# A change to a kernel

A Trainium2 kernel in Tile for eight cores. Each change is traced through the code before it is run; then its result is given, and at the end why.

## The inputs

From the reference program:

~~~python
kernel_name = 'mk_conv_preact_d1_conv_nchw768_r2_e411df'
_drawn_inputs = setup_float32
def setup_float32(seed: int=0):
    np.random.seed(seed)
    _w = jnp.asarray
    def _rec_inputs():
        import jax
        import jax.numpy as jnp
        _gk = jax.random.key(0)
        x = -0.0002221 + 1 * jax.random.normal(jax.random.fold_in(_gk, 1), (32, 384, 32, 32), jnp.float32)
        return x
    x = _rec_inputs()
    def _L0_conv_setup():
        import jax, jax.numpy as jnp
        import numpy as np
        DIM = 384
        HEADS = 12
        B, C, H, W = (32, DIM, 32, 32)
        key = jax.random.key(0)
        k1, k2, k3, k4 = jax.random.split(key, 4)
        x = jax.random.normal(k1, (B, C, H, W), dtype=jnp.float32)
        scale = 1.0 / np.sqrt(DIM)
        qkv_w = jax.random.normal(k2, (DIM, DIM), dtype=jnp.float32) * scale
        temp = jnp.ones((HEADS, 1), dtype=jnp.float32)
        out_w = jax.random.normal(k3, (DIM, DIM), dtype=jnp.float32) * scale
        out_b = jax.random.normal(k4, (DIM,), dtype=jnp.float32) * 0.01
        return {'x': x, 'qkv_w': qkv_w, 'temp': temp, 'out_w': out_w, 'out_b': out_b}
    _L0_conv_all = _L0_conv_setup()
    _L0_conv_in = {k: v for k, v in _L0_conv_all.items() if k in ('qkv_w', 'temp', 'out_w', 'out_b')}
    del _L0_conv_all
    return {'x': x, 'L0_conv_qkv_w': _L0_conv_in['qkv_w'], 'L0_conv_temp': _L0_conv_in['temp'], 'L0_conv_out_w': _L0_conv_in['out_w'], 'L0_conv_out_b': _L0_conv_in['out_b']}
def setup_float32(seed=0):
    import zlib
    import numpy as np
    out = dict(_drawn_inputs(seed))
    spreads = {'L0_conv_temp': (1.0, 0.6)}
    factors = {'L0_conv_out_b': 6.263}
    for name, (base, spread) in spreads.items():
        noise = np.random.default_rng([zlib.crc32(name.encode()), seed]).standard_normal(out[name].shape)
        drawn = base * np.exp(spread * noise) if base else spread * noise
        out[name] = jnp.asarray(drawn.astype(out[name].dtype))
    for name, factor in factors.items():
        out[name] = (out[name] * factor).astype(out[name].dtype)
    return out
def setup_inputs():
    return {k: jnp.asarray(v).astype(jnp.bfloat16) for k, v in setup_float32(0).items()}
~~~

## The kernel

This version passes the check below.

~~~python
from contextlib import ExitStack
from concourse import mybir
from concourse.libnrt import PhysicalAddress, get_dma_mask_from_physical, logical_to_physical_core_id
BF = mybir.dt.bfloat16
F32 = mybir.dt.float32
I32 = mybir.dt.int32
ET = mybir.EngineType
ALU = mybir.AluOpType
ACTF = mybir.ActivationFunctionType
AX = mybir.AxisListType
NB = 4
NLAND = 2
NWARM = 11
NPRE = 2
PIECES = [[[(0, 1), (1, 3)], [(0, 2), (2, 3)]]] * 2 + [[[(0, 3)], [(0, 2), (2, 3)]]] * (NB - 3) + [[[(0, 3)], [(0, 3)]]]
SEM = {}
for _b in range(NB):
    for _u in range(2):
        for _k, _ in PIECES[_b][_u]:
            for _s in range(7):
                SEM[_b, _s, _u, _k] = len(SEM)
FREE = len(SEM)
def input_shard_spec():
    return {"x": (("core_a", "core_b", "hbm"), None, None, None)}
def _route(src, dst, node):
    return PhysicalAddress.from_phys(dst, node_id=node), get_dma_mask_from_physical(src, dst)
def kernel(tc, ins, outs):
    nc = tc.nc
    V, A, T, P = nc.vector, nc.scalar, nc.tensor, nc.gpsimd
    out = outs[0]
    o4 = out.rearrange("b (p k) (u v) w -> b u p k (v w)", k=3, u=2)
    x = ins["x"].rearrange("b (p k) h w -> b p k (h w)", k=3)
    with ExitStack() as es:
        cp = es.enter_context(tc.sbuf_pool(name="const", bufs=1))
        sb = es.enter_context(tc.sbuf_pool(name="sb", bufs=2))
        s1 = es.enter_context(tc.sbuf_pool(name="s1", bufs=1))
        ps = es.enter_context(tc.psum_pool(name="ps", bufs=1))
        def big(tag="e"):
            return ps.tile([128, 512], F32, tag=tag, name=tag, bufs=3)
        def small(shape, dt):
            return ps.tile(shape, dt, tag="sm", name="sm", bufs=2)
        xt = [cp.tile([128, 3, 1024], BF, name=f"x{b}") for b in range(NB)]
        land = [[cp.tile([128, 2, 1536], BF, name=f"land{r}_{s}") for s in range(7)] for r in range(NLAND)]
        qn = cp.tile([128, 3, 384], BF, name="qn")
        on = cp.tile([128, 3, 384], BF, name="on")
        tb = cp.tile([128, 12], BF, name="tb")
        bb = cp.tile([128, 3], BF, name="bb")
        for k in range(3):
            for u in range(2):
                nc.sync.dma_start(out=xt[0][:, k, u * 512:u * 512 + 512], in_=x[0, :, k, u * 512:u * 512 + 512])
        nc.sync.dma_start(out=qn[:], in_=ins["L0_conv_qkv_w"].rearrange("(j p) c -> p j c", p=128))
        nc.sync.dma_start(out=on[:], in_=ins["L0_conv_out_w"].rearrange("(p k) c -> p k c", k=3))
        nc.sync.dma_start(out=tb[:], in_=ins["L0_conv_temp"].rearrange("h o -> (h o)").partition_broadcast(128))
        nc.sync.dma_start(out=bb[:], in_=ins["L0_conv_out_b"].rearrange("(p k) -> p k", k=3))
        for b in range(1, NB):
            nc.sync.dma_start(out=xt[b][:], in_=x[b])
        ident = cp.tile([128, 128], BF, name="ident")
        G = cp.tile([128, 128], F32, name="G")
        Gd = cp.tile([128, 128], F32, name="Gd")
        Ga = cp.tile([128, 128], F32, name="Ga")
        msk = cp.tile([128, 3, 12], F32, name="msk")
        msk2 = cp.tile([128, 2, 12], F32, name="msk2")
        E = cp.tile([128, 384], BF, name="E")
        ones = cp.tile([128, 128], BF, name="ones")
        wrm = cp.tile([128, 512], BF, name="wrm")
        eps5 = cp.tile([128, 2], F32, name="eps5")
        eps8 = cp.tile([128, 24], F32, name="eps8")
        zero = cp.tile([1, 128], BF, name="zero")
        mhalf = cp.tile([128, 1], F32, name="mhalf")
        scr = cp.tile([128, 1], F32, name="scr")
        piTs = [cp.tile([128, 1024], BF, name=f"piT{i}") for i in range(2)]
        V.memset(wrm[:].bitcast(F32), 0.5)
        V.memset(scr[:], 1.0)
        V.memset(eps5[:, 0:1], 0.0)
        V.memset(eps5[:, 1:2], 1e-5)
        V.memset(eps8[:], 1e-8)
        V.memset(mhalf[:], -0.5)
        V.memset(ones[:], 1.0)
        V.memset(zero[:], 0.0)
        for t in piTs:
            V.memset(t[:].bitcast(F32), 0.0)
        ND = 2176.0 / 3072.0
        def band(t, pattern, mult, width):
            P.affine_select(out=t, in_=t, compare_op=ALU.is_ge, fill=0.0, base=0, pattern=pattern, channel_multiplier=mult)
            P.affine_select(out=t, in_=t, compare_op=ALU.is_ge, fill=0.0, base=width - 1,
                            pattern=[[-s, n] for s, n in pattern], channel_multiplier=-mult)
        P.memset(ident[:], 1.0)
        band(ident[:], [[-1, 128]], 1, 1)
        P.memset(G[:], 0.25)
        band(G[:].rearrange("p (g f) -> p g f", f=4), [[-4, 32], [0, 4]], 1, 4)
        P.tensor_scalar(out=Gd[:], in0=G[:], scalar1=ND, scalar2=None, op0=ALU.mult)
        P.tensor_scalar(out=Ga[:], in0=G[:], scalar1=1.0 / 3072.0, scalar2=None, op0=ALU.mult)
        P.memset(msk[:], 1.0)
        band(msk[:], [[128, 3], [-32, 12]], 1, 32)
        def late_consts():
            P.memset(msk2[:], 1.0)
            band(msk2[:].rearrange("p a (j h) -> p (a j) h", h=4), [[0, 6], [-32, 4]], 1, 32)
            P.memset(E[:], 1.0)
            band(E[:], [[1, 384]], -32, 32)
        bias = cp.tile([128, 3], F32, name="bias")
        maskt = cp.tile([128, 3, 12], F32, name="maskt")
        w1T = cp.tile([128, 3, 384], BF, name="w1T")
        w2T = cp.tile([128, 3, 3, 128], BF, name="w2T")
        cc = es.enter_context(tc.collective(replica_groups=[list(range(8))],
                                            shared_outs=[t[:] for lr in land for t in lr],
                                            sems=FREE + NB - NLAND))
        def warm(n, rhs=None):
            if n:
                pd = big()
                for _ in range(n):
                    T.matmul(pd[:], lhsT=wrm[:, :128], rhs=wrm[:] if rhs is None else rhs, start=True, stop=True)
        def bn(b, st, pieces, lo, hi):
            for n in range(lo, hi):
                k, a, e = pieces[n]
                V.bn_stats(out=st[:, n], in_=xt[b][:, k, a:e])
        FULL = [(k, u * 512, u * 512 + 512) for k in range(3) for u in range(2)]
        PART = [(0, 0, 512), (1, 0, 512), (1, 512, 640), (2, 0, 512), (2, 512, 1024)]
        def fold(b, st, pg):
            mv = sb.tile([128, 2], F32, name="mv")
            nm = sb.tile([128, 1], F32, name="nm")
            ve = sb.tile([128, 1], F32, name="ve")
            rs = sb.tile([128, 1], F32, name="rs")
            mh = sb.tile([128, 2], BF, name="mh")
            gs = sb.tile([128, 2], F32, name="gs")
            wp = sb.tile([128, 3, 384], BF, name="wp")
            def aggr():
                V.bn_aggr(out=mv[:], in_=st[:, 0:6 if b else 5])
            def ex2():
                V.scalar_tensor_tensor(out=mv[:, 1:2], in0=mv[:, 0:1], scalar=mv[:, 0:1], in1=mv[:, 1:2],
                                       op0=ALU.mult, op1=ALU.add)
            def group():
                if b:
                    T.matmul(pg[:], lhsT=G[:], rhs=eps5[:], start=True, stop=False)
                T.matmul(pg[:], lhsT=(G if b else Gd)[:], rhs=mv[:], start=False, stop=True)
            def evac():
                V.tensor_scalar(out=nm[:], in0=pg[:, 0:1], scalar1=pg[:, 0:1], scalar2=-1.0, op0=ALU.mult, op1=ALU.mult)
            def msq():
                V.tensor_copy(gs[:], pg[:])
            def var():
                V.tensor_scalar(out=ve[:], in0=nm[:], scalar1=pg[:, 1:2], scalar2=1e-5, op0=ALU.add, op1=ALU.max)
                P.tensor_tensor(out=rs[:], in0=ve[:], in1=mhalf[:], op=ALU.pow)
            def mhi():
                V.tensor_copy(mh[:, 0:1], gs[:, 0:1])
            def mlo():
                V.tensor_tensor(out=mh[:, 1:2], in0=gs[:, 0:1], in1=mh[:, 0:1], op=ALU.subtract)
            def scale():
                for k in range(3):
                    V.tensor_scalar(out=wp[:, k], in0=w1T[:, k], scalar1=rs[:], scalar2=None, op0=ALU.mult)
            return (wp, mh), [aggr, ex2, group, evac, msq, var, mhi, mlo, scale]
        def stats0():
            xb = xt[0]
            pg = small([128, 2], F32)
            st = sb.tile([128, 6, 6], F32, name="st")
            sa = sb.tile([128, 2, 2], F32, name="sa")
            ja = s1.tile([128, 512], BF, name="ja")
            for n, (k, a, e) in enumerate([(0, 512, 1024), (1, 640, 1024)]):
                A.activation(out=ja[:, :e - a], in_=xb[:, k, a:e], func=ACTF.Identity, accum_out=sa[:, n, 0:1])
                A.activation(out=ja[:, :e - a], in_=xb[:, k, a:e], func=ACTF.Square, accum_out=sa[:, n, 1:2])
            T.matmul(pg[:], lhsT=G[:], rhs=eps5[:], start=True, stop=False)
            for n in range(2):
                T.matmul(pg[:], lhsT=Ga[:], rhs=sa[:, n], start=False, stop=False)
            def w1tr(k):
                pt = big("em"[k % 2])[:].bitcast(BF)
                for j in range(3):
                    T.transpose(pt[:, j * 128:(j + 1) * 128], qn[:, j, k:384:3], ident[:])
                A.copy(w1T[:, k], pt[:, :384])
            w1tr(0)
            bn(0, st, PART, 0, 5)
            res, steps = fold(0, st, pg)
            for f in steps[:3]:
                f()
            w1tr(1)
            w1tr(2)
            for f in steps[3:7]:
                f()
            late_consts()
            V.tensor_copy(bias[:], bb[:])
            V.tensor_copy(maskt[:, 0], tb[:])
            steps[7]()
            for j in (2, 1, 0):
                V.tensor_tensor(out=maskt[:, j], in0=msk[:, j], in1=maskt[:, 0], op=ALU.mult)
            steps[8]()
            for j in range(3):
                pt = big("em"[j % 2])[:].bitcast(BF)
                for k in range(3):
                    T.transpose(pt[:, k * 128:(k + 1) * 128], on[:, k, j * 128:(j + 1) * 128], ident[:])
                A.mul(w2T[:, j].rearrange("p k m -> p (k m)"), pt[:, :384], -1.0)
            warm(NPRE)
            return res
        def sample(b, wp, mh, fill, more):
            xb = xt[b]
            if more:
                st1 = sb.tile([128, 6, 6], F32, name="st")
            nbn = iter(range(6))
            def stat(n=1):
                for _ in range(n if more else 0):
                    i = next(nbn)
                    bn(b + 1, st1, FULL, i, i + 1)
            w = sb.tile([128, 3, 1024], BF, name="w")
            wq = sb.tile([128, 3, 1024], BF, name="wq")
            wqT = sb.tile([128, 3, 8, 128], BF, name="wqT")
            nrm = sb.tile([128, 3, 2], F32, name="nrm")
            inv = sb.tile([128, 3], F32, name="inv")
            Bm = sb.tile([128, 3, 12], BF, name="Bm")
            nb = sb.tile([128, 3], F32, name="nb")
            pws, pts = {}, {}
            half = [slice(0, 512), slice(512, 1024)]
            def mm(j, u, ks=(0, 1, 2)):
                if 0 in ks:
                    pws[j, u] = big("em"[u])
                pw = pws[j, u]
                for k in ks:
                    T.matmul(pw[:], lhsT=wp[:, k, j * 128:(j + 1) * 128], rhs=xb[:, k, half[u]], start=(k == 0), stop=(k == 2))
            def sq(j, u):
                A.activation(out=wq[:, j, half[u]], in_=pws[j, u][:], func=ACTF.Square, bias=nb[:, j:j + 1],
                             accum_out=nrm[:, j, u:u + 1])
            def cpw(j, u, eng):
                if eng is V:
                    V.tensor_scalar(out=w[:, j, half[u]], in0=pws[j, u][:], scalar1=nb[:, j:j + 1], scalar2=None, op0=ALU.add)
                else:
                    A.activation(out=w[:, j, half[u]], in_=pws[j, u][:], func=ACTF.Identity, bias=nb[:, j:j + 1])
            def nadd(js):
                V.tensor_tensor(out=inv[:, js], in0=nrm[:, js, 0], in1=nrm[:, js, 1], op=ALU.add)
            def nmax(js):
                V.tensor_scalar(out=inv[:, js], in0=inv[:, js], scalar1=1e-24, scalar2=None, op0=ALU.max)
            def nboth(j):
                V.tensor_scalar(out=inv[:, j:j + 1], in0=nrm[:, j, 0:1], scalar1=nrm[:, j, 1:2], scalar2=1e-24,
                                op0=ALU.add, op1=ALU.max)
            def nrec(js):
                V.reciprocal(inv[:, js], inv[:, js])
            def nmask(js):
                n = js.stop - js.start
                V.tensor_tensor(out=Bm[:, js], in0=maskt[:, js], in1=inv[:, js].unsqueeze(2).to_broadcast([128, n, 12]),
                                op=ALU.mult)
            def tr(j):
                pt = pts[j] = big("eme"[j])[:].bitcast(BF)
                for t in range(8):
                    T.transpose(pt[:, t * 128:(t + 1) * 128], wq[:, j, t * 128:(t + 1) * 128], ident[:])
            def trc(j, eng):
                o = wqT[:, j].rearrange("p t m -> p (t m)")
                if eng is A:
                    A.copy(o, pts[j][:])
                else:
                    V.tensor_copy(o, pts[j][:])
            mm(0, 0, (0, 1))
            pb = small([128, 3, 2], F32)
            for j in range(3):
                for k in range(3):
                    T.matmul(pb[:, j], lhsT=wp[:, k, j * 128:(j + 1) * 128], rhs=mh[:], start=(k == 0), stop=(k == 2))
            mm(0, 0, (2,))
            V.tensor_reduce(out=nb[:], in_=pb[:], axis=AX.X, op=ALU.add, negate=True)
            for j, u in ((0, 1), (1, 0), (1, 1), (2, 0), (2, 1)):
                mm(j, u)
            for j in range(3):
                for u in range(2):
                    sq(j, u)
            js01, js2 = slice(0, 2), slice(2, 3)
            stat(2 if b else 1)
            cpw(0, 0, V)
            if b:
                stat()
            cpw(0, 1, V)
            cpw(1, 0, V)
            nadd(js01)
            nmax(js01)
            nrec(js01)
            nmask(js01)
            nboth(2)
            nrec(js2)
            nmask(js2)
            cpw(1, 1, A)
            tr(0)
            cpw(2, 0, A)
            pss = small([128, 8, 12], F32)
            T.matmul(pss[:].rearrange("p t h -> p (t h)"), lhsT=zero[:], rhs=zero[:, :96], start=True, stop=False)
            for j in range(3):
                for t in range(8):
                    T.matmul(pss[:, t], lhsT=wq[:, j, t * 128:(t + 1) * 128], rhs=Bm[:, j], start=False,
                             stop=(j == 2 and t == 7))
            tr(1)
            tr(2)
            trc(0, V)
            if b < 2:
                warm(2)
            mx = sb.tile([128, 8], F32, name="mx")
            V.tensor_reduce(out=mx[:], in_=pss[:], axis=AX.X, op=ALU.max)
            sc = sb.tile([128, 8, 12], F32, name="sc")
            V.tensor_tensor(out=sc[:], in0=pss[:], in1=mx[:].unsqueeze(2).to_broadcast([128, 8, 12]), op=ALU.subtract)
            A.activation(out=sc[:], in_=sc[:], func=ACTF.Exp)
            if b:
                stat()
            trc(1, A)
            if b:
                trc(2, A)
            fill(False)
            cpw(2, 1, A)
            fill(True)
            pd = small([128, 2, 12], F32)
            T.matmul(pd[:].rearrange("p a h -> p (a h)"), lhsT=G[:], rhs=eps8[:], start=True, stop=False)
            se = sb.tile([128, 8], F32, name="se")
            V.tensor_reduce(out=se[:], in_=sc[:], axis=AX.X, op=ALU.add)
            V.reciprocal(se[:], se[:])
            pi = sb.tile([128, 8, 12], BF, name="pi")
            V.tensor_tensor(out=pi[:], in0=sc[:], in1=se[:].unsqueeze(2).to_broadcast([128, 8, 12]), op=ALU.mult)
            piT = piTs[b % 2]
            ptp = small([12, 1024], BF)
            for t in range(8):
                T.transpose(ptp[:, t * 128:(t + 1) * 128], pi[:, t], ident[:])
            if b:
                stat()
            else:
                trc(2, V)
            V.tensor_copy(piT[0:12, :512], ptp[:, :512])
            A.copy(piT[0:12, 512:], ptp[:, 512:])
            stat()
            y = sb.tile([128, 3, 1024], BF, name="y")
            ot = sb.tile([128, 2, 3, 512], BF, name="ot")
            pps, pos, pbs = {}, {}, {}
            pooled = b > 0 and more
            def expand(u, j):
                pps[u, j] = big()
                T.matmul(pps[u, j][:], lhsT=E[:, j * 128:(j + 1) * 128], rhs=piT[:, half[u]], start=True, stop=True)
            def resid(u, k):
                pos[u, k] = big("m")
                if u == 0 or not pooled:
                    T.matmul(pos[u, k][:], lhsT=ident[:], rhs=xb[:, k, half[u]], start=True, stop=False)
            def pe(u, j):
                pbs[u, j] = sb.tile([128, 512], BF, tag="pb", name="pb", bufs=4)
                if b:
                    A.mul(pbs[u, j][:], pps[u, j][:], na[:, j:j + 1])
                else:
                    A.copy(pbs[u, j][:], pps[u, j][:])
            def ym(u, j):
                V.tensor_tensor(out=y[:, j, half[u]], in0=w[:, j, half[u]], in1=pbs[u, j][:], op=ALU.mult)
            def yd(u, j):
                V.scalar_tensor_tensor(out=y[:, j, half[u]], in0=pps[u, j][:], scalar=na[:, j:j + 1], in1=w[:, j, half[u]],
                                       op0=ALU.mult, op1=ALU.mult)
            def mm2(u, k, js):
                if u == 1:
                    resid(1, k)
                for j in js:
                    T.matmul(pos[u, k][:], lhsT=ow[:, j, k], rhs=y[:, j, half[u]],
                             start=(pooled and u == 1 and j == js[0]), stop=(j == js[-1]))
            def ev(u, k):
                if u == 1 and pooled:
                    tmp = sb.tile([128, 512], BF, tag="tmp", name="tmp", bufs=3)
                    A.activation(out=tmp[:], in_=pos[u, k][:], func=ACTF.Identity, bias=bias[:, k:k + 1])
                    P.tensor_tensor(out=ot[:, u, k], in0=tmp[:], in1=xb[:, k, half[u]], op=ALU.add)
                else:
                    A.activation(out=ot[:, u, k], in_=pos[u, k][:], func=ACTF.Identity, bias=bias[:, k:k + 1])
            for t in range(8):
                T.matmul(pd[:], lhsT=ones[:], rhs=pi[:, t].unsqueeze(1).to_broadcast([128, 2, 12]), start=False, stop=False)
            for j in range(3):
                if b == 0 and j == 1:
                    expand(0, 0)
                for t in range(8):
                    T.matmul(pd[:, 0, 4 * j:4 * j + 4], lhsT=wqT[:, j, t], rhs=pi[:, t, 4 * j:4 * j + 4],
                             start=False, stop=(j == 2 and t == 7))
            for j in range(0 if b else 1, 3):
                expand(0, j)
            for k in range(3):
                resid(0, k)
            dm = sb.tile([128, 2, 3, 4], F32, name="dm")
            ds = sb.tile([128, 2, 3], F32, name="ds")
            na = sb.tile([128, 3], F32, name="na")
            res = steps = None
            if more:
                res, steps = fold(b + 1, st1, small([128, 2], F32))
            def step(i):
                if more:
                    steps[i]()
            V.tensor_tensor(out=dm[:].rearrange("p a j h -> p a (j h)"), in0=pd[:], in1=msk2[:], op=ALU.mult)
            if b:
                step(0)
            V.tensor_reduce(out=ds[:], in_=dm[:], axis=AX.X, op=ALU.add)
            if b:
                step(1)
            else:
                for j in range(3):
                    pe(0, j)
                ym(0, 0)
            V.reciprocal(na[:], ds[:, 0])
            V.tensor_tensor(out=na[:], in0=ds[:, 1], in1=na[:], op=ALU.mult)
            if b == 0:
                ow = s1.tile([128, 3, 3, 128], BF, name="ow")
                def fw(j):
                    V.tensor_scalar(out=ow[:, j], in0=w2T[:, j], scalar1=na[:, j:j + 1], scalar2=None, op0=ALU.mult)
                fw(0)
                fw(1)
                ym(0, 1)
                ym(0, 2)
                A.mul(ow[:, 2], w2T[:, 2], na[:, 2:3])
                expand(1, 0)
                for j in range(3):
                    T.matmul(pos[0, 0][:], lhsT=ow[:, j, 0], rhs=y[:, j, half[0]], start=False, stop=(j == 2))
                    if j < 2:
                        expand(1, j + 1)
                stat()
                pe(1, 0)
                ev(0, 0)
                pe(1, 1)
                pe(1, 2)
                ym(1, 0)
                stat()
                ym(1, 1)
                ym(1, 2)
                stat(2)
                step(0)
                step(1)
                for k in (1, 2):
                    mm2(0, k, (0, 1, 2))
                    ev(0, k)
                exchange(0, ot, PIECES[0][:1])
                mm2(1, 0, (0, 1, 2))
                mm2(1, 1, (0, 1, 2))
                step(2)
                mm2(1, 2, (0, 1, 2))
                warm(2)
                for k in range(3):
                    ev(1, k)
                for i in range(3, 9):
                    step(i)
                exchange(0, ot, [[], PIECES[0][1]])
                return ot, None, res
            ow = w2T
            js = (1, 0, 2)
            yd(0, 1)
            for j in (0, 2):
                pe(0, j)
            step(2)
            step(3)
            ym(0, 0)
            step(4)
            ym(0, 2)
            step(5)
            expand(1, 1)
            for n, j in enumerate(js):
                T.matmul(pos[0, 0][:], lhsT=ow[:, j, 0], rhs=y[:, j, half[0]], start=False, stop=(j == js[-1]))
                if n < 2:
                    expand(1, (0, 2)[n])
            pe(1, 0)
            pe(1, 2)
            ev(0, 0)
            yd(1, 1)
            step(6)
            ym(1, 0)
            step(7)
            ym(1, 2)
            step(8)
            for k in (1, 2):
                mm2(0, k, js)
                ev(0, k)
            exchange(b, ot, PIECES[b][:1])
            for k in range(2):
                mm2(1, k, js)
                ev(1, k)
            def rest(evac):
                if evac:
                    ev(1, 2)
                    exchange(b, ot, [[], PIECES[b][1][1:] if more else PIECES[b][1]])
                else:
                    mm2(1, 2, js)
            if more:
                exchange(b, ot, [[], PIECES[b][1][:1]])
            else:
                rest(False)
                rest(True)
            return ot, rest, res
        def exchange(b, ot, halves):
            lr = land[b % NLAND]
            parts = [(u, k0, k1) for u, hs in enumerate(halves) for k0, k1 in hs]
            for arm in tc.SwitchCoreId([ET.Pool, ET.SP]):
                me = arm.logical % 8
                base = arm.logical - me
                def own(u, k0, k1):
                    nc.sync.dma_start(out=o4[b, u, :, k0:k1], in_=ot[:, u, k0:k1])
                def got(s, u, k0, k1):
                    src = logical_to_physical_core_id(base + 1 + s, arm.node_id_4)
                    n = bin(get_dma_mask_from_physical(src, arm.pa.phys)).count("1")
                    piece = lr[s][:, u, k0 * 512:k1 * 512]
                    for p0, p1 in PIECES[b][u]:
                        if k0 <= p0 and p1 <= k1:
                            cc.wait_inc(cc.sems[SEM[b, s, u, p0]], n, acquire=[piece])
                    nc.sync.dma_start(out=o4[4 * (s + 1) + b, u, :, k0:k1],
                                      in_=piece.rearrange("p (k f) -> p k f", f=512))
                if me == 0:
                    if b == 0 and parts[0][0] == 0:
                        cc.wait_entry_barrier(synchronizes=[])
                        own(0, 0, 1)
                        got(0, 0, 0, 1)
                        own(0, 1, 2)
                        own(0, 2, 3)
                        got(0, 0, 1, 3)
                        for s in range(1, 7):
                            got(s, 0, 0, 1)
                    elif b == 0:
                        own(1, 0, 3)
                        got(0, 1, 0, 3)
                        for u, k0, k1 in [(0, 1, 3)] + parts:
                            for s in range(1, 7):
                                got(s, u, k0, k1)
                    else:
                        for p in parts:
                            own(*p)
                        for p in parts:
                            got(0, *p)
                        for p in parts:
                            for s in range(1, 7):
                                got(s, *p)
                        if parts[-1] == (1, 2, 3) and b - 1 + NLAND < NB:
                            for s in range(7):
                                dst = logical_to_physical_core_id(base + 1 + s, arm.node_id_4)
                                pa, mask = _route(arm.pa.phys, dst, arm.node_id_4)
                                cc.remote_sem_update(cc.sems[FREE + b - 1], pid=pa.pnc, routing_id=pa.rid,
                                                     dma_engine_mask=mask & -mask, release=[land[(b - 1) % NLAND][s][:]])
                else:
                    dst = logical_to_physical_core_id(base, arm.node_id_4)
                    pa, mask = _route(arm.pa.phys, dst, arm.node_id_4)
                    if b >= NLAND and parts[0][0] == 0:
                        cc.wait_inc(cc.sems[FREE + b - NLAND], 1, acquire=[], block_collective=True)
                    for u, k0, k1 in parts:
                        cc.remote_dma(lr[me - 1][:, u, k0 * 512:k1 * 512], ot[:, u, k0:k1].rearrange("p k f -> p (k f)"),
                                      remote_sem=cc.sems[SEM[b, me - 1, u, k0]], pid=pa.pnc,
                                      routing_id=pa.rid, dma_engine_mask=mask)
        with tc.manual_schedule(engines={ET.PE, ET.Activation, ET.DVE, ET.Pool}):
            A.activation(out=scr[:], in_=scr[:], func=ACTF.Exp)
            warm(NWARM)
            nxt = stats0()
            fill = lambda evac: None
            for b in range(NB):
                ot, rest, nxt = sample(b, *nxt, fill, b + 1 < NB)
                fill = rest or (lambda evac: None)
~~~

## The check

Each version is built for the chip and then run in the instruction-level simulator with its race detector on. The run must end, and the outputs must be finite and agree with the reference within bounds. A version can fail by a data race, a semaphore race, a deadlock, NaN or inf, wrong values, a read of memory that it has not written, or a refusal by the build. The simulator fills memory that was never written with NaN and refuses most reads of bytes that still belong to an earlier tile. Tile gives a tile its slot at its first write; tiles of one tag take their slots in the order in which the code first writes them, while other ready work may be reordered; a deadlock over slots is found when the kernel is built. The race detector takes semaphore waits and drains, with what follows from them, as order. Queue order serves between TensorE's matmuls and transposes, except in the row-tile case below; on another engine it does not order a compute instruction's write after an earlier compute instruction's read, whatever the distance. It also counts as data races, when nothing orders them, two engines on one PSUM bank and 32-partition quadrant, reads included; two matmuls from different row tiles of one tiling mode into one bank and quadrant; and two Pool instructions in which different Q7 cores both read or both write the same 16 partitions, the cores being counted from each operand's start partition. A wait on an engine's compute instruction covers its earlier compute instructions. Most reads of SBUF or PSUM bytes last written under another tensor's name are refused, padding included.

## Change 1, to the kernel above

~~~diff
--- before.py
+++ after.py
@@ -14,12 +14,16 @@
 NPRE = 2
 PIECES = [[[(0, 1), (1, 3)], [(0, 2), (2, 3)]]] * 2 + [[[(0, 3)], [(0, 2), (2, 3)]]] * (NB - 3) + [[[(0, 3)], [(0, 3)]]]
 SEM = {}
+FREE = 0
 for _b in range(NB):
     for _u in range(2):
         for _k, _ in PIECES[_b][_u]:
             for _s in range(7):
-                SEM[_b, _s, _u, _k] = len(SEM)
-FREE = len(SEM)
+                if (_b - NLAND, _s, _u, _k) in SEM:
+                    SEM[_b, _s, _u, _k] = SEM[_b - NLAND, _s, _u, _k]
+                else:
+                    SEM[_b, _s, _u, _k] = FREE
+                    FREE += 1
 def input_shard_spec():
     return {"x": (("core_a", "core_b", "hbm"), None, None, None)}
 def _route(src, dst, node):
@@ -145,11 +149,12 @@
                 V.tensor_tensor(out=mh[:, 1:2], in0=gs[:, 0:1], in1=mh[:, 0:1], op=ALU.subtract)
             def scale():
                 for k in range(3):
-                    V.tensor_scalar(out=wp[:, k], in0=w1T[:, k], scalar1=rs[:], scalar2=None, op0=ALU.mult)
+                    (P if b == 1 else V).tensor_scalar(out=wp[:, k], in0=w1T[:, k], scalar1=rs[:], scalar2=None, op0=ALU.mult)
             return (wp, mh), [aggr, ex2, group, evac, msq, var, mhi, mlo, scale]
         def stats0():
             xb = xt[0]
             pg = small([128, 2], F32)
+            late_consts()
             st = sb.tile([128, 6, 6], F32, name="st")
             sa = sb.tile([128, 2, 2], F32, name="sa")
             ja = s1.tile([128, 512], BF, name="ja")
@@ -173,7 +178,6 @@
             w1tr(2)
             for f in steps[3:7]:
                 f()
-            late_consts()
             V.tensor_copy(bias[:], bb[:])
             V.tensor_copy(maskt[:, 0], tb[:])
             steps[7]()
@@ -215,8 +219,8 @@
                 A.activation(out=wq[:, j, half[u]], in_=pws[j, u][:], func=ACTF.Square, bias=nb[:, j:j + 1],
                              accum_out=nrm[:, j, u:u + 1])
             def cpw(j, u, eng):
-                if eng is V:
-                    V.tensor_scalar(out=w[:, j, half[u]], in0=pws[j, u][:], scalar1=nb[:, j:j + 1], scalar2=None, op0=ALU.add)
+                if eng is not A:
+                    eng.tensor_scalar(out=w[:, j, half[u]], in0=pws[j, u][:], scalar1=nb[:, j:j + 1], scalar2=None, op0=ALU.add)
                 else:
                     A.activation(out=w[:, j, half[u]], in_=pws[j, u][:], func=ACTF.Identity, bias=nb[:, j:j + 1])
             def nadd(js):
@@ -255,43 +259,66 @@
                 for u in range(2):
                     sq(j, u)
             js01, js2 = slice(0, 2), slice(2, 3)
-            stat(2 if b else 1)
-            cpw(0, 0, V)
-            if b:
+            pss = small([128, 8, 12], F32)
+            res = steps = None
+            def step(i):
+                if more:
+                    steps[i]()
+            if b:
+                stat(2)
+                cpw(0, 0, V)
                 stat()
-            cpw(0, 1, V)
-            cpw(1, 0, V)
+                cpw(0, 1, V)
+                cpw(1, 0, V)
+            else:
+                res, steps = fold(1, st1, small([128, 2], F32))
+                stat(4)
+                cpw(0, 0, V)
+                stat()
             nadd(js01)
             nmax(js01)
             nrec(js01)
             nmask(js01)
+            if b == 0:
+                stat()
             nboth(2)
+            if b == 0:
+                step(0)
             nrec(js2)
             nmask(js2)
-            cpw(1, 1, A)
             tr(0)
+            if b:
+                cpw(1, 1, A)
+            else:
+                step(1)
+                cpw(0, 1, A)
+                cpw(1, 0, A)
             cpw(2, 0, A)
-            pss = small([128, 8, 12], F32)
             T.matmul(pss[:].rearrange("p t h -> p (t h)"), lhsT=zero[:], rhs=zero[:, :96], start=True, stop=False)
             for j in range(3):
                 for t in range(8):
                     T.matmul(pss[:, t], lhsT=wq[:, j, t * 128:(t + 1) * 128], rhs=Bm[:, j], start=False,
                              stop=(j == 2 and t == 7))
+            if b == 0:
+                step(2)
             tr(1)
             tr(2)
-            trc(0, V)
+            if b:
+                trc(0, V)
             if b < 2:
                 warm(2)
             mx = sb.tile([128, 8], F32, name="mx")
             V.tensor_reduce(out=mx[:], in_=pss[:], axis=AX.X, op=ALU.max)
             sc = sb.tile([128, 8, 12], F32, name="sc")
             V.tensor_tensor(out=sc[:], in0=pss[:], in1=mx[:].unsqueeze(2).to_broadcast([128, 8, 12]), op=ALU.subtract)
+            if b == 0:
+                for i in (3, 4, 5):
+                    step(i)
             A.activation(out=sc[:], in_=sc[:], func=ACTF.Exp)
             if b:
                 stat()
             trc(1, A)
-            if b:
-                trc(2, A)
+            trc(2, A)
             fill(False)
             cpw(2, 1, A)
             fill(True)
@@ -299,7 +326,11 @@
             T.matmul(pd[:].rearrange("p a h -> p (a h)"), lhsT=G[:], rhs=eps8[:], start=True, stop=False)
             se = sb.tile([128, 8], F32, name="se")
             V.tensor_reduce(out=se[:], in_=sc[:], axis=AX.X, op=ALU.add)
+            if b == 0:
+                step(6)
             V.reciprocal(se[:], se[:])
+            if b == 0:
+                step(7)
             pi = sb.tile([128, 8, 12], BF, name="pi")
             V.tensor_tensor(out=pi[:], in0=sc[:], in1=se[:].unsqueeze(2).to_broadcast([128, 8, 12]), op=ALU.mult)
             piT = piTs[b % 2]
@@ -309,14 +340,19 @@
             if b:
                 stat()
             else:
-                trc(2, V)
+                trc(0, V)
             V.tensor_copy(piT[0:12, :512], ptp[:, :512])
-            A.copy(piT[0:12, 512:], ptp[:, 512:])
-            stat()
+            if b:
+                A.copy(piT[0:12, 512:], ptp[:, 512:])
+                stat()
+            else:
+                V.tensor_copy(piT[0:12, 512:], ptp[:, 512:])
+                cpw(1, 1, V)
+                step(8)
             y = sb.tile([128, 3, 1024], BF, name="y")
             ot = sb.tile([128, 2, 3, 512], BF, name="ot")
             pps, pos, pbs = {}, {}, {}
-            pooled = b > 0 and more
+            pooled = more
             def expand(u, j):
                 pps[u, j] = big()
                 T.matmul(pps[u, j][:], lhsT=E[:, j * 128:(j + 1) * 128], rhs=piT[:, half[u]], start=True, stop=True)
@@ -351,7 +387,7 @@
             for t in range(8):
                 T.matmul(pd[:], lhsT=ones[:], rhs=pi[:, t].unsqueeze(1).to_broadcast([128, 2, 12]), start=False, stop=False)
             for j in range(3):
-                if b == 0 and j == 1:
+                if b == 0 and j == 2:
                     expand(0, 0)
                 for t in range(8):
                     T.matmul(pd[:, 0, 4 * j:4 * j + 4], lhsT=wqT[:, j, t], rhs=pi[:, t, 4 * j:4 * j + 4],
@@ -360,15 +396,13 @@
                 expand(0, j)
             for k in range(3):
                 resid(0, k)
+                if b == 0 and k < 2:
+                    expand(1, k)
             dm = sb.tile([128, 2, 3, 4], F32, name="dm")
             ds = sb.tile([128, 2, 3], F32, name="ds")
             na = sb.tile([128, 3], F32, name="na")
-            res = steps = None
-            if more:
+            if b and more:
                 res, steps = fold(b + 1, st1, small([128, 2], F32))
-            def step(i):
-                if more:
-                    steps[i]()
             V.tensor_tensor(out=dm[:].rearrange("p a j h -> p a (j h)"), in0=pd[:], in1=msk2[:], op=ALU.mult)
             if b:
                 step(0)
@@ -383,73 +417,64 @@
             V.tensor_tensor(out=na[:], in0=ds[:, 1], in1=na[:], op=ALU.mult)
             if b == 0:
                 ow = s1.tile([128, 3, 3, 128], BF, name="ow")
-                def fw(j):
-                    V.tensor_scalar(out=ow[:, j], in0=w2T[:, j], scalar1=na[:, j:j + 1], scalar2=None, op0=ALU.mult)
-                fw(0)
-                fw(1)
+                def fw(j, ks, eng):
+                    if eng is A:
+                        A.mul(ow[:, j, ks], w2T[:, j, ks], na[:, j:j + 1])
+                    else:
+                        V.tensor_scalar(out=ow[:, j, ks], in0=w2T[:, j, ks], scalar1=na[:, j:j + 1], scalar2=None, op0=ALU.mult)
+                k0, k12 = slice(0, 1), slice(1, 3)
+                js = (0, 1, 2)
                 ym(0, 1)
+                fw(0, k0, V)
+                fw(1, k0, V)
+                fw(2, k0, A)
                 ym(0, 2)
-                A.mul(ow[:, 2], w2T[:, 2], na[:, 2:3])
-                expand(1, 0)
-                for j in range(3):
+                for j in js:
                     T.matmul(pos[0, 0][:], lhsT=ow[:, j, 0], rhs=y[:, j, half[0]], start=False, stop=(j == 2))
-                    if j < 2:
-                        expand(1, j + 1)
-                stat()
+                    if j == 0:
+                        expand(1, 2)
+                fw(2, k12, A)
+                fw(0, k12, V)
+                fw(1, k12, V)
                 pe(1, 0)
+                V.tensor_tensor(out=y[:, 2, half[1]], in0=pps[1, 2][:], in1=w[:, 2, half[1]], op=ALU.mult)
                 ev(0, 0)
+                mm2(0, 1, js)
                 pe(1, 1)
+                ym(1, 0)
+                ym(1, 1)
+                ev(0, 1)
+                mm2(0, 2, js)
+                ev(0, 2)
+            else:
+                ow = w2T
+                js = (1, 0, 2)
+                yd(0, 1)
+                for j in (0, 2):
+                    pe(0, j)
+                step(2)
+                step(3)
+                ym(0, 0)
+                step(4)
+                ym(0, 2)
+                step(5)
+                expand(1, 1)
+                for n, j in enumerate(js):
+                    T.matmul(pos[0, 0][:], lhsT=ow[:, j, 0], rhs=y[:, j, half[0]], start=False, stop=(j == js[-1]))
+                    if n < 2:
+                        expand(1, (0, 2)[n])
+                pe(1, 0)
                 pe(1, 2)
+                ev(0, 0)
+                yd(1, 1)
+                step(6)
                 ym(1, 0)
-                stat()
-                ym(1, 1)
+                step(7)
                 ym(1, 2)
-                stat(2)
-                step(0)
-                step(1)
+                step(8)
                 for k in (1, 2):
-                    mm2(0, k, (0, 1, 2))
+                    mm2(0, k, js)
                     ev(0, k)
-                exchange(0, ot, PIECES[0][:1])
-                mm2(1, 0, (0, 1, 2))
-                mm2(1, 1, (0, 1, 2))
-                step(2)
-                mm2(1, 2, (0, 1, 2))
-                warm(2)
-                for k in range(3):
-                    ev(1, k)
-                for i in range(3, 9):
-                    step(i)
-                exchange(0, ot, [[], PIECES[0][1]])
-                return ot, None, res
-            ow = w2T
-            js = (1, 0, 2)
-            yd(0, 1)
-            for j in (0, 2):
-                pe(0, j)
-            step(2)
-            step(3)
-            ym(0, 0)
-            step(4)
-            ym(0, 2)
-            step(5)
-            expand(1, 1)
-            for n, j in enumerate(js):
-                T.matmul(pos[0, 0][:], lhsT=ow[:, j, 0], rhs=y[:, j, half[0]], start=False, stop=(j == js[-1]))
-                if n < 2:
-                    expand(1, (0, 2)[n])
-            pe(1, 0)
-            pe(1, 2)
-            ev(0, 0)
-            yd(1, 1)
-            step(6)
-            ym(1, 0)
-            step(7)
-            ym(1, 2)
-            step(8)
-            for k in (1, 2):
-                mm2(0, k, js)
-                ev(0, k)
             exchange(b, ot, PIECES[b][:1])
             for k in range(2):
                 mm2(1, k, js)
@@ -484,6 +509,7 @@
                     nc.sync.dma_start(out=o4[4 * (s + 1) + b, u, :, k0:k1],
                                       in_=piece.rearrange("p (k f) -> p k f", f=512))
                 if me == 0:
+                    six = range(1, 7)
                     if b == 0 and parts[0][0] == 0:
                         cc.wait_entry_barrier(synchronizes=[])
                         own(0, 0, 1)
@@ -491,23 +517,23 @@
                         own(0, 1, 2)
                         own(0, 2, 3)
                         got(0, 0, 1, 3)
-                        for s in range(1, 7):
+                        for s in six:
                             got(s, 0, 0, 1)
-                    elif b == 0:
-                        own(1, 0, 3)
-                        got(0, 1, 0, 3)
-                        for u, k0, k1 in [(0, 1, 3)] + parts:
-                            for s in range(1, 7):
-                                got(s, u, k0, k1)
+                    elif parts == [(1, 0, 2)] and b == 0:
+                        own(1, 0, 2)
+                        for s in six:
+                            got(s, 0, 1, 3)
+                        for s in range(7):
+                            got(s, 1, 0, 2)
                     else:
                         for p in parts:
                             own(*p)
                         for p in parts:
                             got(0, *p)
                         for p in parts:
-                            for s in range(1, 7):
+                            for s in six:
                                 got(s, *p)
-                        if parts[-1] == (1, 2, 3) and b - 1 + NLAND < NB:
+                        if parts[-1] == (1, 2, 3) and 0 < b <= NB - NLAND:
                             for s in range(7):
                                 dst = logical_to_physical_core_id(base + 1 + s, arm.node_id_4)
                                 pa, mask = _route(arm.pa.phys, dst, arm.node_id_4)
~~~

### Trace

1. The hunks in order.
- `SEM`/`FREE`: samples 2 and 3 reuse the semaphores of samples 0 and 1; `FREE` becomes a count.
- `scale`: `wp` of fold 1 is written on Pool.
- `late_consts()` moves to the head of `stats0` (`msk2`, `E`).
- `cpw` takes any engine.
- `sample`: for b=0, all of fold(1) moves into the score phase; `pss` is requested earlier; copies of `w`, `wqT` and `piT` change engine; `pooled = more`; `expand(1, 0)` and `expand(1, 1)` move into the residual loop; `ow` is folded in pieces; b=0 now joins the common tail with `rest`.
- `exchange`: a new branch for b=0 `(1,0,2)`; the free-update condition changes to `0 < b <= NB - NLAND`.

2. Semaphore table. Sample 0 has keys (u,k) = (0,0),(0,1),(1,0),(1,2) times 7, so 0..27; sample 1 takes 28..55; `FREE` ends at 56. Sample 2 needs (0,0),(1,0),(1,2), all in sample 0. Sample 3 needs (0,0),(1,0), both in sample 1. `sems=FREE + NB - NLAND` is 58, so `FREE + b - 1` is 56 at b=1 and 57 at b=2, in range. The senders wait on `FREE + b - NLAND`: 56 at b=2 and 57 at b=3. The numbers match.

3. Can an increment of sample 2 meet sample 0's wait? The sender, at b=2 with `parts[0][0] == 0`, runs `cc.wait_inc(cc.sems[FREE + b - NLAND], 1, ..., block_collective=True)` before any `remote_dma` of that sample. Core 0 raises 56 only at b=1 with `parts[-1] == (1, 2, 3)`, with `release=[land[0][s]]`. That release follows the output DMAs that read `land[0][s]`, and each of those follows its own `wait_inc`. Thus each of sample 0's waits precedes the increments of sample 2, provided every piece was fetched; step 4 checks that. Samples 1 and 3 go the same way through 57. The repeated wait is of an increment of n by name; the seven sender arms already wait on one `FREE` number each with 1, which shows that arms do not add up. The mask per (s, core 0) is fixed, so n is the same at both uses.

4. Fetches of sample 0. First exchange: parts (0,0,1),(0,1,3); own all three, `got(0, ...)` for both, `six` for (0,0,1). Second: `PIECES[0][1][:1]` gives `parts` [(1,0,2)], so the new branch takes own (1,0,2), `six` for (0,1,3), all seven for (1,0,2). Third, from `rest`: [(1,2,3)] goes to the `else`: own, `got(0)`, `six`. Every piece is waited once and every output slice written once. The condition `0 < b` keeps b=0 from updating `FREE - 1`. At b=1 and b=2 the last part is (1,2,3); at b=3 it is (1,0,3), so no update. Complete.

5. Pool operands. `P.tensor_scalar` reads `w1T` and `rs` and writes `wp`, all SBUF, all from partition 0. The Trainium skill's PSUM page bars GpSimd from PSUM; the new Pool add in `ev` reads `tmp` and `xb`, also SBUF. `cpw` is called with V or A only. `rs` is written by Pool's pow one step before, and Tile carries that dependency. No bar here.

6. Statistics for b=0: `stat(4)`, `stat()`, `stat()` give six before `step(0)`, so `bn_aggr` reads six written rows. For b≥1: 2+1+1+1+1=6, unchanged. Steps 0..8 each occur once: 0 after `nboth`, 1 after `nmask(js2)`, 2 on TensorE after `pss`, 3–5 after the subtract, 6, 7, then 8.

7. Tag `sm`, two slots, first writes in b=0: `pb`, `pss`, fold-1 `pg`, `pd`, `ptp`. `pss` takes the slot of `stats0`'s `pg`, read out by its `var`. The new `pg` takes `pb`'s, freed by the `nb` reduce. `pd` takes `pss`'s, freed by the subtract. `ptp` takes `pg`'s, freed by `var` on V, which stands before `se`. Does V wait on a later TensorE instruction? `evac` needs `step(2)`, which TensorE issues straight after the `pss` matmuls. No cycle.

8. Tag `e`, three slots: pw00, pw10, pw20, pt0, pt2, warm, expand(0,0..2), expand(1,0..2). pt2 needs pw10 freed by `cpw(1, 0, A)`, which follows only the squares. expand(0,*) need pt0 (`trc(0, V)`), pt2 (`trc(2, A)`) and warm's. expand(1,0) is written before `pe(0,0)` in the code: can it lock? `pe(0,0)` on ScalarE needs only `pps[0,0]`, already issued by TensorE, and a `pb` buffer; ScalarE's earlier items are `trc`, the Exp and `cpw(2, 1, A)`, none behind expand(1,0). expand(1,1) waits on `pe(0,1)` likewise, expand(1,2) on `pe(0,2)`. They drain.

9. Tag `m`: pw01, pw11, pw21, pt1, three residuals. pt1 follows `cpw(0, 1, A)`; the residuals need pt1 (`trc(1, A)`), pw21 (`cpw(2, 1, A)`) and pw11 (`cpw(1, 1, V)`, after the `piT` copies). V waits there for `ptp`, issued earlier. Then `mm2(1,0)` and `mm2(1,1)` use slots freed by `ev(0,*)`, and `pos[1,2]` in sample 1 the slot freed by `cpw(1, 1, A)`. `pb`: the fifth buffer, `pe(1,1)`, needs `ym(0,0)`, early on V.

10. Values. `w` for b=0: (0,0) V, (0,1),(1,0),(2,0),(2,1) A, (1,1) V; all six. `y[:, 2, half[1]]` reads `pps[1, 2]` and `w`: one PSUM input, legal. `na` sits in `ow` for every j, k: k0 then k12 for 0, 1, 2. For u=1, `start` is true at `js[0]`, with x added on Pool, so x enters once. For u=0 the identity matmul starts the bank. `rest` captures this sample's `ow`, `y`, `js`, `ot`; `y` and `ot` have two buffers and sample 2 is the first to reuse them, after `rest`.

11. Early `late_consts` writes `E` and `msk2` before all reads, on Pool ahead of the pow. Nothing waits on a later instruction.

12. The riskiest access is the reused arrival semaphore; the `wait_inc` on `FREE + b - NLAND`, paired with `release=[land[...]]`, orders it. The slot order with `expand(1, k)` ahead of its `pe` drains by ScalarE alone. The forecast is that the version passes, with residual doubt on the repeated waits.

Verdict before the run: it passes the check (chance of passing: 84 in 100).

### Result

The version passed the check.

## Why change 1 passed

A near version failed with a semaphore race:

~~~text
concourse.bass_interp.WorkerRaceCondition: Worker process crashed during simulation: 4 (exit code 1), 5 (exit code 1), 6 (exit code 1), 7 (exit code 1), 8 (exit code 1)
Worker 4 raised bass_rust.SemaphoreRace: Pool (I-122754) clears semaphore 156:collective_55_88 from 9 to 0 but is not ordered after these increments of it, which may then land after it:
core 0 (I-5071) (incremented it to 9)
(The other workers' errors are in this exception's `raised`, and on stderr.)
~~~

From that version to this one:

~~~diff
--- before.py
+++ after.py
@@ -534,5 +534,5 @@
                             for s in six:
                                 got(s, *p)
-                        if parts[-1] == (1, 2, 3) and b - 1 + NLAND < NB:
+                        if parts[-1] == (1, 2, 3) and 0 < b <= NB - NLAND:
                             for s in range(7):
                                 dst = logical_to_physical_core_id(base + 1 + s, arm.node_id_4)
~~~

The easiest place to break was sample 0's last exchange. Joining the common tail, b=0 now sends `[(1, 2, 3)]` alone through `rest`, so it falls into the `else` branch of `exchange`, which raises the landing-buffer signal. In the earlier kernel `elif b == 0` took every second-half exchange of sample 0, so the old test never met b=0.

In the near version `b - 1 + NLAND < NB` is 1 < 4 at b=0. Core 0 then runs `cc.remote_sem_update(cc.sems[FREE + b - 1], ...)` with number 56 - 1 = 55. That is no landing signal: counting the `SEM` loop, 55 is sample 1's last arrival semaphore, (s, u, k) = (6, 1, 2). No sender arm waits on it with `wait_inc`.

The message fits: `collective_55_88` is cleared "from 9 to 0" while core 0's increment to 9 is not ordered before the clear. The 8 below it is likely the join's padding to core 0's announced count; n is not printed. By the message the detector reports a clear that is not ordered after a remote increment of the same semaphore, which may then land after it.

`0 < b <= NB - NLAND` admits b=1 and b=2 only, numbers 56 and 57, each awaited by `cc.sems[FREE + b - NLAND]` with `block_collective=True`. That wait, with `release=`, also orders the reused arrival numbers. The deciding rule comes from the message and the code.

On a chip. No chip run of this version is shown, and a pass in the simulator leaves that open.

The trace in hindsight. The forecast was right. Step 4 decided it: "The condition `0 < b` keeps b=0 from updating `FREE - 1`", which is the near version's fault exactly.

Step 8 is false in "`cpw(1, 0, A)`, which follows only the squares": `cpw(0, 1, A)` stands between them. It too reads a finished bank, so the slots still drain. Step 5's "one step before" is off by the fold's own list: the pow is in `var`, step 5, and `scale` is step 8; Tile carries the dependency either way.

Step 3's "which shows that arms do not add up" was a guess from other waits; the settled fact is that a dependent inside an arm waits for that arm's count. Step 12 ranked the reused arrival semaphores first; the near run points to the signal condition. The pass settles, for the simulator, the doubt left on the repeated waits.

To carry over. When a change moves an exchange into another branch, evaluate the branch's signal condition and semaphore index for that sample: here b=0 turned `FREE + b - 1` into an arrival semaphore that no sender awaits.
